# A change to a kernel

A Trainium2 kernel in raw Bass. Each change is traced through the code before it is run; then its result is given, and at the end why.

## The inputs

From the reference program:

~~~python
kernel_name = 'mk_perceiver_d2_seqx_r4_4034c3'
~~~

The reference program's inputs, by name, type and shape:

~~~text
x: float32 [2, 64, 1024]
ctx_4096: float32 [2, 1024, 1024]
L0_xattn_W_lin1: float32 [128, 512]
L0_xattn_b_lin1: float32 [128]
L0_xattn_W_lin2: float32 [128, 512]
L0_xattn_b_lin2: float32 [128]
L0_xattn_W_conv1: float32 [64, 128]
L0_xattn_W_conv2: float32 [128, 128]
L0_xattn_W_conv3: float32 [64, 256]
L0_attn_wq: float32 [1024, 1024]
L0_attn_wk: float32 [1024, 1024]
L0_attn_wv: float32 [1024, 1024]
L0_attn_wo: float32 [1024, 1024]
L0_ffn_W_base: float32 [1024, 1024]
L0_ffn_b_base: float32 [1024]
L0_ffn_W_gate: float32 [8, 1024]
L0_ffn_W_thr: float32 [1024]
L0_ffn_b_thr: float32 [1]
L0_ffn_A_w: float32 [8, 16, 1024]
L0_ffn_B_w: float32 [8, 1024, 16]
L1_xattn_Wq: float32 [1024, 4096]
L1_xattn_Wk: float32 [1024, 512]
L1_xattn_Wv: float32 [1024, 512]
L1_xattn_Wo: float32 [4096, 1024]
L1_attn_wq: float32 [4096, 1024]
L1_attn_wk: float32 [1024, 1024]
L1_attn_wv: float32 [1024, 1024]
L1_attn_wo: float32 [1024, 4096]
L1_ffn_router_weight: float32 [64, 1024]
L1_ffn_router_bias: float32 [64]
L1_ffn_expert_bias: float32 [64, 1024]
~~~

## The kernel

This version passes the check below. Parts that the changes do not touch are left out, as marked.

~~~python
from contextlib import ExitStack
import concourse.bass as bass
from concourse import mybir
F32 = mybir.dt.float32
F16 = mybir.dt.float16
I32 = mybir.dt.int32
U32 = mybir.dt.uint32
ALU = mybir.AluOpType
ACT = mybir.ActivationFunctionType
AX = mybir.AxisListType
P = 128
B, C, N = 2, 64, 1024
NBLK = N // P
METHODS = 4
KW = 10
# ... lines 16 to 20 left out
HALF = BP // 2
# ... lines 22 to 28 left out
KT = N // P
KV = N + C
CHUNK = 4096
SLOTS = 3
CTX_OPEN = 28
ARENA = 19616
H0 = 2
WEIGHTS = (["aq0", "aq1", "ak0", "ak1", "av0", "av1", "ao0", "ao1", "base0", "base1"]
           + [f"xq{i}" for i in range(8)] + ["xk", "xv"] + [f"xo{i}" for i in range(8)]
           + [f"sq{i}" for i in range(8)] + ["sk0", "sk1", "sv0", "sv1"] + [f"so{i}" for i in range(8)])
# ... lines 39 to 45 stand in the diff
KVT = 9
SPLIT_FROM = WEIGHTS.index("base0")
SPLIT = WEIGHTS[SPLIT_FROM:]
PARTS = 4
PART = CHUNK // PARTS
WSCALE = 256.0
def build(nc, a, out):
    ctx = ExitStack()
    with ctx:
        def sb(name, shape, dt):
            return ctx.enter_context(nc.sbuf_tensor(name, shape, dt))
        def sem(name):
            return ctx.enter_context(nc.semaphore(name))
        def dram(name, shape, dt=F32):
            return nc.dram_tensor(name, shape, dt, kind="Internal").ap()
        x = sb("x", [P, N], F32)
        ident = sb("ident", [P, P], F32)
# ... lines 63 to 113 left out
        def place(n, *dims):
            lo = spot[0]
            spot[0] += n
            assert spot[0] <= ARENA, spot[0]
            return arena[:, lo:lo + n]
        def heads(ap, n):
            return ap.rearrange("p (h n) -> p h n", n=n)
# ... lines 121 to 123 left out
        aq, ak, av, rot = place(N), place(N), place(N), place(N)
# ... lines 125 to 128 left out
        wgate = place(KT * GATES).rearrange("p (k n) -> p k n", k=KT)
        lora_b, bbase = place(N), place(N)
        gates, lora, loraT, bthr = place(GATES + 1), place(P), place(P), place(1)
        spot[0] = common
        sq = place(4 * N)
        soT = heads(sq, P)
        xqT = place(4 * N).rearrange("p (b h n) -> p b h n", b=B, h=32)
        sqT = heads(arena[:, common + 4 * N:common + 8 * N], P)
        shared = spot[0]
        vlat = place(512)
        xp = place(2 * KV).rearrange("p (k n) -> p k n", k=2)
# ... lines 140 to 147 stand in the diff
        wroute = place(KT * 64).rearrange("p (k n) -> p k n", k=KT)
        ebias, rbias = place(N), place(64)
        route = place(5 * 64).rearrange("p (k n) -> p k n", k=5)
        rT = place(P)
        xqTs = xqT.rearrange("p b h n -> p (b h n)").bitcast(F16).rearrange("p (z b h n) -> p z b h n", z=2, b=B, h=32)
        vlats = vlat.bitcast(F16).rearrange("p (z n) -> p z n", z=2)
        xpTs = xpT.rearrange("p k t n -> p k (t n)").bitcast(F16).rearrange("p k (z t n) -> p k z t n", z=2, t=KVT)
        soTs = sq.bitcast(F16).rearrange("p (z h n) -> p z h n", z=2, h=32)
        gsum = sb("gsum", [P, 2, 4, 4], F32)
        xsum = sb("xsum", [P, 2, 8], F32)
# ... lines 158 to 183 left out
        hTs = wlin[:].rearrange("p w l n -> p (w l n)").bitcast(F16).rearrange("p (z k n) -> p z k n", z=2, k=KT)
# ... lines 185 to 194 left out
        ps_s = ctx.enter_context(nc.psum_tensor("ps_s", [P, 2, 2, 512], F32))
        ps_pt = ctx.enter_context(nc.psum_tensor("ps_pt", [P, 2, 512], F32))
        ps_o = ctx.enter_context(nc.psum_tensor("ps_o", [P, 512], F32))
        ps_vh = ctx.enter_context(nc.psum_tensor("ps_vh", [P, 512], F32))
# ... lines 199 to 204 left out
        y_ps = (ps_vh[:], ps_f)
        x_bank = (ps_o, ps_vh)
        proj_bank = (ps_o[:], ps_h)
        keys_d = dram("keys_d", (64, P))
        feat_d = [dram(f"feat_d{l}", (P, N)) for l in range(2)]
        sorted_d = [dram(f"sorted_d{r}", (METHODS * N, C)) for r in range(RUNS)]
        names = ("xk_lo xk_hi ctx0_lo ctx0_hi xv_in ctx1_in ctx2_in ctx3_in x_in ident_in coord_in const_in vchain minmax_ready minmax_all pow_ready pow_done ln_ready feat_out0 "
                 "keyT_ps keycol_ready keys_out keyrow_in keyrow_free rank_ready fnT_ps fnT_ev "
                 "fsr_in fsT_ps fsT_ev fc_in fh_ready wp_ps wp_ev c16_ready c32_ready hc_ps hc_ready "
                 "counted key_ready fsp_ready stats_ready ctx_ps ctx_ev "
                 "wp_low xt_ready s_done y_done t_done att_done hrow_ev o_done row_max sub_done exp_done row_sum recip_ready norm_done "
# ... lines 216 to 224 stand in the diff
        slot_in = [sem(f"slot_in{i}") for i in range(SLOTS)]
        ctx_place = {"xk": ring[:, 0, :], "ctx0": ring[:, 2, :], "xv": ring[:, 1, :],
                     "ctx1": vals[:, NBLK:2 * NBLK, :].rearrange("p k n -> p (k n)"),
                     "ctx2": arena[:, fs_off:fs_off + CHUNK], "ctx3": ring[:, 2, :]}
        SPLITS = ["xk", "ctx1", "xv", "ctx2", "ctx3"]
        spare_at = {"xk": hc_off, "xv": mx_off, "ctx1": fsr_off, "ctx2": fsr_off + N, "ctx3": o_off}
# ... lines 231 to 252 left out
        def split_parts(nm):
            c = SPLIT.index(nm)
            if c < SPLIT.index("xo0"):
                lo = high_spot + CHUNK // 2 * (c % 2)
                high = arena[:, lo:lo + CHUNK // 2]
            elif nm == "xo0":
                high = arena[:, 0:CHUNK // 2]
            else:
                high = keysT[:].rearrange("p h n -> p (h n)")[:, CHUNK // 2 * (c % 4):CHUNK // 2 * (c % 4 + 1)]
            slot = ring[:, loads[nm][0], :]
            low = slot.bitcast(F16).rearrange("p (q z n) -> p q z n", q=PARTS, z=2)[:, :, 0, :]
            return high.bitcast(F16).rearrange("p (q n) -> p q n", q=PARTS), low, slot.rearrange("p (q n) -> p q n", q=PARTS)
# ... lines 265 to 292 left out
        def _(sp):
            def first_parts(part):
                for nm in FIRST[0:2]:
                    c = slice(CHUNK // 2 * part, CHUNK // 2 * (part + 1))
                    sp.dma_start(ctx_place[nm][:, c], a["wstream"][stream_row[nm]][:, c]).then_inc(S[f"{nm}_{('lo', 'hi')[part]}"], 16)
            sp.dma_start(coord, a["coords"]).then_inc(S["coord_in"], 16)
            sp.dma_start(x[:], a["x"]).then_inc(S["x_in"], 16)
            sp.dma_start(ident[:], a["ident"]).then_inc(S["ident_in"], 16)
            first_parts(0)
            for dst, src in ((lower[:], "lower"),
# ... lines 303 to 305 left out
                sp.dma_start(dst, a[src]).then_inc(S["const_in"], 16)
# ... lines 307 to 318 left out
            def centres_in(r):
# ... lines 320 to 329 left out
                for t in range(2):
                    for h in range(2):
                        src = feat_d[layer]
# ... lines 333 to 401 left out
        def xt_body(pool, u):
# ... lines 403 to 410 left out
            for f in range(2):
# ... lines 412 to 415 left out
                dst = xt[:, u % 2, :, KW * HALF * f:KW * HALF * (f + 1)].rearrange("p t (n k) -> p t n k", k=KW)
# ... lines 417 to 422 left out
        def _(pool):
# ... lines 424 to 475 left out
            def split_kv(lo, hi):
                for i in range(lo, hi):
                    raw, low, high = kv_tile(i)
                    if i:
                        pool.wait_ge(S["kv_split"], i)
                    nc.gpsimd.tensor_copy(kv_tmp, raw).then_inc(S["kv_hi"], 1)
                    pool.wait_ge(S["kv_hi"], i + 1)
                    nc.gpsimd.tensor_tensor(low, raw, kv_tmp, ALU.subtract).then_inc(S["kv_lo"], 1)
                    pool.wait_ge(S["kv_lo"], i + 1)
                    nc.gpsimd.tensor_copy(high, kv_tmp).then_inc(S["kv_split"], 1)
# ... lines 486 to 532 left out
        def sorted_transposes(pe, r, q):
# ... lines 534 to 542 left out
            for k in range(4):
                src = fsp[r][:, 4 * h + k, 128 * t:128 * t + 128]
# ... lines 545 to 547 left out
        def _(pe):
# ... lines 549 to 593 left out
            def scores(u, par, layer):
# ... lines 595 to 605 left out
                for half in range(2):
# ... lines 607 to 609 left out
                    for g in range(4):
                        for k in range(2):
                            for j in range(4):
# ... lines 613 to 615 left out
                                for hb in range(2):
                                    xs = xt[64 * hb:64 * hb + 64, par, k, TROWS * a:TROWS * (a + 1)]
                                    c0 = 32 * (2 * g + k)
# ... lines 619 to 621 left out
            def values(u, par, layer, i):
# ... lines 623 to 629 left out
                bank = y_bank[i % 2]
                for jj in range(per):
                    a = per * i + jj
                    for hl in range(2):
                        for qd in (0, 2, 1, 3):
                            hb, k = divmod(qd, 2)
# ... lines 636 to 647 left out
            def attend(u, par, layer):
# ... lines 649 to 653 left out
                for g in range(4):
                    for j in range(4):
                        a, c0 = tile_at(layer, g, j), P * g + 32 * j
# ... lines 657 to 734 left out
            norms = [0]
            def transpose_tokens(n):
                for h in range(2):
                    pe.wait_ge(S["hn_ready"], 2 * n + h + 1)
                    for k in range(4):
                        mm = nc.tensor.transpose(ps_pt[:, h, k * P:(k + 1) * P], hn[:, (4 * h + k) * P:(4 * h + k + 1) * P], ident[:])
                    mm.then_inc(S["hT_ps"], 1)
                norms[0] = n
            def token_tiles():
                for k in range(KT):
                    if k % 4 == 0:
                        pe.wait_ge(S["hT_ev"], 2 * min(norms[0], 2) + k // 4 + 1)
# ... lines 747 to 753 stand in the diff
                w = chunk(pe, nm)
                bank = bank_for(nm)
                for k in token_tiles():
                    mm = nc.tensor.matmul(bank, hT[:, k, :], w[:, k, :], start=k == 0, stop=k == KT - 1)
                mm.then_inc(S["proj_ps"], 1)
            def split_terms(nm, stationary, emit):
                c = SPLIT.index(nm)
                high, low, _ = split_parts(nm)
                for part in range(PARTS):
                    pe.wait_ge(S["wide_lo"], PARTS * c + part + 1)
                    emit(part, stationary[0], high[:, part], True)
                    emit(part, stationary[0], low[:, part], True)
                pe.wait_ge(S["hT_lo"], 2 * norms[0])
                for part in range(PARTS):
                    emit(part, stationary[1], high[:, part], False)
            def project_split(nm):
                bank = bank_for(nm)
                pe.wait_ge(S["hT_hi"], 2 * norms[0])
                count = [0]
                def emit(part, l, w, first):
                    for k in range(2 * part, 2 * part + 2):
                        count[0] += 1
                        mm = nc.tensor.matmul(bank, l[:, k, :], w[:, 512 * (k % 2):512 * (k % 2) + 512],
                                              start=count[0] == 1, stop=count[0] == 3 * KT)
# ... lines 778 to 783 stand in the diff
                    mm = nc.tensor.matmul(bank[:, 0:cols], hT[:, k, :], w[:, k, :], start=k == 0, stop=k == KT - 1)
# ... lines 785 to 795 stand in the diff
                mm.then_inc(S["turn_ps"], 1)
            def group_scores(n):
                if n >= 2:
                    pe.wait_ge(S["g_masked"], n - 1)
                bank = ps_s[:, 0, n % 2]
# ... lines 801 to 816 left out
            def group_outputs(n):
                pe.wait_ge(S["g_tev"], n + 1)
                if n >= AGROUPS + 2:
                    pe.wait_ge(S["g_olo"], n - 1 - AGROUPS)
                elif n >= 2:
                    pe.wait_ge(S["g_oev"], n - 1)
                bank = proj_bank[n % 2]
# ... lines 824 to 833 left out
            def output_split(names, j):
                c = SPLIT.index(names[j])
                high, low, _ = split_parts(names[j])
                last = j == len(names) - 1
                for h, k in [(h, k) for h in range(2) for k in range(4)] if last else [(h, k) for k in range(4) for h in range(2)]:
                    pe.wait_ge(S["wide_lo"], PARTS * c + k + 1)
# ... lines 840 to 844 left out
                    if last and (h, k) == (0, 3):
                        mm.then_inc(S["y0_ps"], 1)
                mm.then_inc(S["y_ps"] if last else S["w_used"], 1)
            def output_chunk(names, j, oT):
# ... lines 849 to 853 left out
                for h, k in [(h, k) for h in range(2) for k in range(4)] if last else [(h, k) for k in range(4) for h in range(2)]:
# ... lines 855 to 857 left out
                    if last and (h, k) == (0, 3):
                        mm.then_inc(S["y0_ps"], 1)
                mm.then_inc(S["y_ps"] if last else S["w_used"], 1)
            def groups(lo, hi, names, oT, values):
                per = (hi - lo) // len(names)
                def map_chunk(n):
                    if n >= lo and (n - lo) % per == per - 1:
                        pe.wait_ge(*((S["g_olo"], n + 1 - AGROUPS) if n >= AGROUPS else (S["g_oev"], n + 1)))
# ... lines 866 to 869 left out
                pe.wait_ge(S["proj_ev"], PROJ.index(values) + 1)
# ... lines 871 to 885 left out
            pe.wait_ge(S["turn_ev"], 4)
# ... lines 887 to 890 left out
            for h in range(2):
                pe.wait_ge(S["hT_hi"], 2 * norms[0])
                count = [0]
                def emit(part, l, w, first):
                    for k in range(2 * part, 2 * part + 2):
                        count[0] += 1
                        mm = nc.tensor.matmul(y_ps[h], l[:, k, :], w[:, 512 * (k % 2):512 * (k % 2) + 512],
                                              start=count[0] == 1, stop=False, skip_group_check=True)
                        if count[0] == 3 * KT:
                            mm.then_inc(S["w_used"], 1)
                split_terms(f"base{h}", (hTs[:, 0], hTs[:, 1]), emit)
            pe.wait_ge(S["gate_ready"], 1)
            nc.tensor.transpose(ps_pt[:, 0, 0:P], lora, ident[:]).then_inc(S["gateT_ps"], 1)
            pe.wait_ge(S["gateT_ev"], 1)
            for h in range(2):
                nc.tensor.matmul(y_ps[h], loraT, lora_b[:, 512 * h:512 * h + 512], start=False, stop=True, skip_group_check=True)\
# ... lines 907 to 931 stand in the diff
                if n >= 2:
                    pe.wait_ge(S["t_exp"], n - 1)
                else:
                    pe.wait_ge(S["x_ready"], 2)
                qh, ql = (xqTs[:, z, b, 8 * h + 2 * g:8 * h + 2 * g + 2, :].rearrange("p h n -> p (h n)") for z in range(2))
                for i, (l, part) in enumerate(((qh, 1), (qh, 0), (ql, 1))):
# ... lines 938 to 941 left out
                mm.then_inc(S["t_s"], 1)
            def tail_scores(c):
                if c >= 2:
                    pe.wait_ge(S["tail_ev"], c - 1)
                for n in range(8 * c, 8 * c + 8):
                    b, h, g = n // 16, n // 4 % 4, n % 4
                    qh, ql = (xqTs[:, z, b, 8 * h + 2 * g:8 * h + 2 * g + 2, :].rearrange("p h n -> p (h n)") for z in range(2))
                    for i, (l, part) in enumerate(((qh, 1), (qh, 0), (ql, 1))):
                        lo = 2 * N + 64 * part
                        mm = nc.tensor.matmul(x_bank[c % 2][:, 64 * (n % 8):64 * (n % 8) + 64], l, keys16[:, h, b, lo:lo + 64],
# ... lines 952 to 958 stand in the diff
                    if j == 2 and n >= 2:
                        pe.wait_ge(S["t_olo"], n - 1)
                    for k in range(4 * j, min(4 * j + 4, KVT)):
                        lo, hi = k * P, min(k * P + P, KV)
                        if k == KVT - 1 and n >= XTILES // 2:
                            lo = hi - P
                        dst = ps_pt[:, j, (k % 4) * P:(k % 4 + 1) * P] if j < 2 else x_bank[n % 2][0:hi - lo, P:2 * P]
                        mm = nc.tensor.transpose(dst, xp[:, n % 2, lo:hi], ident[:])
                    mm.then_inc(S["t_t"], 1)
            def x_outputs(n):
                b, h, g = n // 16, n // 4 % 4, n % 4
                hb = slice(h * P, (h + 1) * P)
                pe.wait_ge(S["t_plo"], 3 * n + 3)
                for k in range(KVT):
                    if k < KVT - 1:
                        (vl, vh), (ph, pl) = (vals16[:, NBLK * b + k, 512 * z:512 * z + 512] for z in range(2)), (xpTs[:, n % 2, z, k, :] for z in range(2))
# ... lines 975 to 1007 stand in the diff
            small_product("route", wroute, 64)
            pe.wait_ge(S["route_ready"], 1)
            nc.tensor.transpose(ps_pt[0:64, 0, 0:P], route[:, 4, :], ident[:]).then_inc(S["routeT_ps"], 1)
            pe.wait_ge(S["routeT_ev"], 1)
            for h in range(2):
                mm = nc.tensor.matmul(y_ps[h], rT[0:64, :], ebias[0:64, 512 * h:512 * h + 512], start=True, stop=True)
            mm.then_inc(S["y_ps"], 1)
        @block.scalar
        def _(act):
            for h in range(2):
                act.wait_ge(S["fnT_ps"], h + 1)
                nc.scalar.copy(fn[:, 4 * h:4 * h + 4, :], ps_f.rearrange("p (k c) -> p k c", k=4)).then_inc(S["fnT_ev"], 1)
            def ctx_out(lo, hi):
                for g in range(lo, hi):
                    c, j = divmod(g, 8)
                    act.wait_ge(S["ctx_ps"], g + 1)
                    if j < 4:
                        lo_ = (c // 2) * KV + (c % 2) * 512
                        dst = keysT[:, j, lo_:lo_ + 512]
                    else:
                        dst = vals[:, 4 * c + j - 4, :]
                    if c == 0:
                        nc.scalar.copy(dst, ctx_bank(g)).then_inc(S["ctx_ev"], 1)
                    else:
                        nc.scalar.activation(dst, ctx_bank(g), ACT.Copy, scale=1.0 / WSCALE).then_inc(S["ctx_ev"], 1)
# ... lines 1033 to 1040 left out
            def sorted_out(r, q):
# ... lines 1042 to 1045 left out
                nc.scalar.copy(fs[r % 2][:, t, 5 + 512 * h:5 + 512 * h + 512], sorted_bank(r, q)).then_inc(S["fsT_ev"], 1)
            def high_parts(lo, hi):
                for n in range(lo, hi):
                    nm, k = SPLITS[n // KT], n % KT
                    if k == 0:
                        if nm[0] == "c":
                            act.wait_ge(S[nm + "_in"], 16)
                        act.wait_ge(S["ctx_ps"], 4 if nm == "xk" else 8 if nm == "xv" else 1)
                        if nm == "ctx3":
                            act.wait_ge(S["keyT_ps"], 1)
                        if nm[0] == "x":
                            w = ctx_place[nm]
                            nc.scalar.activation(w, w, ACT.Copy, scale=WSCALE).then_inc(S["scaled"], 1)
                            act.wait_ge(S["scaled"], 1 + (nm == "xv"))
                    if k >= 2:
                        act.wait_ge(S["lo_done"], n - 1)
                    nc.scalar.copy(pair(nm, k)[0], raw_tile(nm, k)).then_inc(S["hi_done"], 1)
            done = 0
            for g in range(CTX_OPEN - 1):
                ctx_out(g, g + 1)
                if g == 4:
                    act.wait_ge(S["keyT_ps"], 1)
                    nc.scalar.copy(keycol, ps_f[0:64, 0:P]).then_inc(S["keycol_ready"], 1)
# ... lines 1069 to 1102 left out
            def exponentials(u):
                act.wait_ge(S["sub_done"], u + 1)
                pr = p_sb[:, u % 2, :, 0:TROWS]
                nc.scalar.activation(pr, pr, ACT.Exp, scale=0.125).then_inc(S["exp_done"], 1)
            def probs_out(u):
# ... lines 1108 to 1110 left out
                nc.scalar.copy(pt_sb, pt_bank).then_inc(S["pt_ev"], 1)
            def rows_out(u):
# ... lines 1113 to 1116 left out
                nc.scalar.copy(h_sb[:, 0:w], h_bank[:, 0:w]).then_inc(S["hrow_ev"], 1)
# ... lines 1118 to 1142 left out
            def tokens_out(n):
                if n < 2 or n == 4:
                    for h in range(2):
                        act.wait_ge(S["hT_ps"], 2 * n + h + 1)
                        nc.scalar.copy(hT[:, 4 * h:4 * h + 4, :], heads(ps_pt[:, h], P)).then_inc(S["hT_ev"], 1)
                if n in (1, 2, 3):
                    for h in range(2):
                        act.wait_ge(S["hT_ps"], 2 * n + h + 1)
                        nc.scalar.copy(hTs[:, 0, 4 * h:4 * h + 4, :], heads(ps_pt[:, h], P)).then_inc(S["hT_hi"], 1)
            def split_high(nm, lo=0, hi=PARTS):
                s, v = loads[nm]
                high, _, raw = split_parts(nm)
# ... lines 1155 to 1158 left out
                for q in range(lo, hi):
                    nc.scalar.activation(high[:, q], raw[:, q], ACT.Copy, scale=WSCALE).then_inc(S["wide_hi"], 1)
            def proj_out(nm, dst, rows=P):
                g = PROJ.index(nm)
                act.wait_ge(S["proj_ps"], g + 1)
                w = dst.shape[-1] if len(dst.shape) == 2 else 512
# ... lines 1165 to 1170 stand in the diff
                    nc.scalar.copy(dst, src).then_inc(S["proj_ev"], 1)
            def turn_out(nm, dst):
                n = TURNS.index(nm)
                act.wait_ge(S["turn_ps"], n + 1)
                src = ps_pt[:, n % 2]
                src = src.rearrange("p (h b n) -> p h b n", h=4, b=B) if len(dst.shape) == 4 else heads(src, P)
                nc.scalar.copy(dst, src).then_inc(S["turn_ev"], 1)
            def group_exp(n, scale):
# ... lines 1179 to 1184 left out
            def group_turn_out(n):
# ... lines 1186 to 1188 left out
                nc.scalar.copy((gpT if n < AGROUPS else spT)[:, n % 2], heads(ps_pt[:, n % 2], P)).then_inc(S["g_tev"], 1)
            def group_out(n):
                act.wait_ge(S["g_pv"], n + 1)
                if n < AGROUPS:
                    q = slice(64 * (n % 2), 64 * (n % 2) + 64)
                    dst = aoT[q, 4 * (n // 2):4 * (n // 2) + 4, :]
                    src = heads(proj_bank[n % 2][q, :], P)
                else:
                    dst = soTs[:, 0, 4 * (n - AGROUPS):4 * (n - AGROUPS) + 4, :]
                    src = heads(proj_bank[n % 2], P)
                nc.scalar.copy(dst, src).then_inc(S["g_oev"], 1)
# ... lines 1200 to 1225 left out
            proj_out("gates", gates[:, 0:GATES])
            act.wait_ge(S["gate_max"], 1)
            nc.scalar.activation(tiny[:, 8:16], gates[:, 128:136], ACT.Exp, bias=tiny[:, 1:2], accum_out=tiny[:, 2:3])
            nc.scalar.activation(tiny[:, 4:5], tiny[:, 3:4], ACT.Exp, scale=-1.0).then_inc(S["gate_exp"], 1)
            split_high("xq0")
            act.wait_ge(S["gateT_ps"], 1)
            nc.scalar.copy(loraT, ps_pt[:, 0, 0:P]).then_inc(S["gateT_ev"], 1)
# ... lines 1233 to 1243 stand in the diff
            def x_exp(n):
# ... lines 1245 to 1250 stand in the diff
                nc.scalar.activation(xp[:, k, N:KV], xtail[:, n, :], ACT.Exp, bias=xsum[:, k, 3:4],
                                     scale=root, accum_out=xsum[:, k, 5:6]).then_inc(S["t_exp"], 1)
            def x_turn_out(n):
                for j in range(3):
                    m = 3 * n + j
                    if j == 0 and n >= 2:
                        act.wait_ge(S["t_pv"], n - 1)
                    act.wait_ge(S["t_t"], m + 1)
                    if j < 2:
                        nc.scalar.copy(xpTs[:, n % 2, 0, 4 * j:4 * j + 4, :], heads(ps_pt[:, j], P)).then_inc(S["t_tev"], 1)
# ... lines 1261 to 1271 stand in the diff
            tail_out(0)
            x_exp(0)
# ... lines 1274 to 1284 stand in the diff
                split_high(f"xo{i}")
            split_high("sq0")
# ... lines 1287 to 1304 stand in the diff
            act.wait_ge(S["route_max"], 1)
            nc.scalar.activation(route[:, 1, :], route[:, 1, :], ACT.Exp, bias=tiny[:, 1:2], accum_out=tiny[:, 2:3])\
                .then_inc(S["route_exp"], 1)
            act.wait_ge(S["routeT_ps"], 1)
            nc.scalar.copy(rT[0:64, :], ps_pt[0:64, 0, 0:P]).then_inc(S["routeT_ev"], 1)
        @block.vector
        def _(dve):
            chain = [0]
            def link(ins):
                chain[0] += 1
                ins.then_inc(S["vchain"], 1)
                dve.wait_ge(S["vchain"], chain[0])
# ... lines 1317 to 1340 left out
            V.tensor_scalar(f0, x[:], small[:, 0:1], small[:, 2:3], ALU.subtract, ALU.mult).then_inc(S["ln_ready"], 1)
# ... lines 1342 to 1362 left out
            for bit in range(9, 0, -1):
                low = (1 << bit) - 1
# ... lines 1365 to 1386 left out
            sv = spread.rearrange("p i m n -> p (i m n)")
# ... lines 1388 to 1480 left out
            def run_output(r):
                layer, b = divmod(r, B)
                O = OUTC[layer]
                if layer:
                    dve.wait_ge(S["fsp_ready"], RUNS if b else 1)
                    raw, dst = arena[:, mxw[r]:mxw[r] + N], f2[b]
# ... lines 1487 to 1573 left out
            def split_low(nm, lo=0, hi=PARTS):
                c = SPLIT.index(nm)
                high, low, raw = split_parts(nm)
# ... lines 1577 to 1585 left out
            def layer_norm(n):
                for h in range(2):
                    c = slice(512 * h, 512 * h + 512)
                    if n:
                        dve.wait_ge(S["y_ps"] if h else S["y0_ps"], n)
                        if n == 1:
                            V.tensor_tensor(x[:, c], x[:, c], y_ps[h], ALU.add).then_inc(S["x_ready"] if h else S["x_half"], 1)
                        else:
                            V.scalar_tensor_tensor(x[:, c], y_ps[h], 1.0 / WSCALE, x[:, c], ALU.mult, ALU.add)\
                                .then_inc(S["x_ready"] if h else S["x_half"], 1)
                        dve.wait_ge(S["x_ready"] if h else S["x_half"], n)
# ... lines 1597 to 1606 left out
            def group_max(n, mask, scale):
# ... lines 1608 to 1617 left out
                V.tensor_scalar(gsum[:, k, 1, :], gsum[:, k, 0, :], -scale, None, ALU.mult).then_inc(S["g_negmax"], 1)
            def group_recip(n):
                dve.wait_ge(S["g_exp"], n + 1)
                V.reciprocal(gsum[:, n % 2, 3, :], gsum[:, n % 2, 2, :]).then_inc(S["g_recip"], 1)
            def group_low(n):
                dve.wait_ge(S["g_oev"], n + 1)
                z = [soTs[:, i, 4 * (n - AGROUPS):4 * (n - AGROUPS) + 4, :] for i in range(2)]
                V.tensor_tensor(z[1], heads(proj_bank[n % 2], P), z[0], ALU.subtract).then_inc(S["g_olo"], 1)
# ... lines 1626 to 1643 left out
            for i, v in enumerate((aq, ak)):
                dve.wait_ge(S["proj_ev"], 2 * i + 2)
# ... lines 1646 to 1653 left out
                V.tensor_tensor(v3, v3, r3, ALU.add).then_inc(S["rope_ready"], 1)
                dve.wait_ge(S["rope_ready"], i + 1)
# ... lines 1656 to 1662 left out
            dve.wait_ge(S["proj_ev"], PROJ.index("gates") + 1)
            link(V.tensor_reduce(tiny[:, 0:1], gates[:, 128:136], AX.X, ALU.max))
            link(V.tensor_scalar(tiny[:, 1:2], tiny[:, 0:1], -1.0, None, ALU.mult))
            V.tensor_tensor(tiny[:, 3:4], gates[:, 136:137], bthr, ALU.add).then_inc(S["gate_max"], 1)
            dve.wait_ge(S["gate_exp"], 1)
# ... lines 1668 to 1670 left out
            link(V.tensor_scalar(tiny[:, 7:8], tiny[:, 7:8], 0.125, None, ALU.mult))
            link(V.tensor_scalar(tiny[:, 8:16], tiny[:, 8:16], tiny[:, 5:6], tiny[:, 7:8], ALU.mult, ALU.subtract))
            link(V.tensor_scalar(tiny[:, 8:16], tiny[:, 8:16], 0.0, None, ALU.max))
            link(V.tensor_reduce(tiny[:, 16:17], tiny[:, 8:16], AX.X, ALU.add))
            link(V.tensor_scalar(tiny[:, 17:18], tiny[:, 16:17], 0.0, None, ALU.is_equal))
            link(V.tensor_tensor(tiny[:, 18:19], tiny[:, 16:17], tiny[:, 17:18], ALU.add))
            link(V.reciprocal(tiny[:, 19:20], tiny[:, 18:19]))
            link(V.tensor_scalar(tiny[:, 24:32], tiny[:, 8:16], tiny[:, 19:20], 2.0 * WSCALE, ALU.mult, ALU.mult))
            V.tensor_tensor(heads(lora, 16), heads(gates[:, 0:128], 16), tiny[:, 24:32].unsqueeze(2).broadcast_to([P, 8, 16]),
                            ALU.mult).then_inc(S["gate_ready"], 1)
# ... lines 1681 to 1707 stand in the diff
                dve.wait_ge(S["t_s"], n + 1)
                link(V.tensor_reduce(xsum[:, k, 0:1], ps_s[:, k].rearrange("p g n -> p (g n)"), AX.X, ALU.max))
                V.tensor_scalar(xsum[:, k, 3:4], xsum[:, k, 0:1], tailmax[:, n:n + 1], -root, ALU.max, ALU.mult)\
                    .then_inc(S["t_max"], 1)
            def tail_max(c):
# ... lines 1713 to 1724 stand in the diff
            for c in range(1, 4):
# ... lines 1726 to 1732 stand in the diff
                    if j < 2:
                        z = [xpTs[:, n % 2, i, 4 * j:4 * j + 4, :] for i in range(2)]
                        src = heads(ps_pt[:, j], P)
                    else:
                        q = slice(64 * (n // 16), 64 * (n // 16) + 64)
                        z = [xpTs[q, n % 2, i, 8, :] for i in range(2)]
                        src = x_bank[n % 2][q, P:2 * P]
                    V.tensor_tensor(z[1], src, z[0], ALU.subtract).then_inc(S["t_plo"], 1)
            def x_low(n):
                b, h, g = n // 16, n // 4 % 4, n % 4
# ... lines 1743 to 1759 stand in the diff
            layer_norm(3)
            tokens_low(3)
            for c in range(SPLIT.index("sq1"), SPLIT.index("so0")):
                split_low(SPLIT[c])
            dve.wait_ge(S["late2_in"], LATE2)
            groups(AGROUPS, AGROUPS + SGROUPS, samebatch, root, [f"so{i}" for i in range(8)])
            layer_norm(4)
            dve.wait_ge(S["proj_ev"], PROJ.index("route") + 1)
            link(V.tensor_tensor(route[:, 1, :], route[:, 0, :], rbias, ALU.add))
            link(V.tensor_reduce(tiny[:, 0:1], route[:, 1, :], AX.X, ALU.max))
            V.tensor_scalar(tiny[:, 1:2], tiny[:, 0:1], -1.0, None, ALU.mult).then_inc(S["route_max"], 1)
# ... lines 1771 to 1778 left out
            dve.wait_ge(S["y_ps"], 5)
# ... lines 1780 to 1856 left out
~~~

## The check

Each version is built for the chip and then run in the instruction-level simulator with its race detector on. The run must end, and the outputs must be finite and agree with the reference within bounds. A version can fail by a data race, a semaphore race, a deadlock, NaN or inf, wrong values, a read of memory that it has not written, or a refusal by the build. The simulator fills memory that was never written with NaN and refuses most reads of bytes that still belong to an earlier tile.

## Change 1, to the kernel above

~~~diff
--- before.py
+++ after.py
@@ -39,7 +39,8 @@
 PROJ = (["aq0", "aq1", "ak0", "ak1", "av0", "av1", "gates"] + [f"xq{i}" for i in range(8)] + ["xk", "xv"]
         + [f"sq{i}" for i in range(8)] + ["sk0", "sk1", "sv0", "sv1", "route"])
 GATES = 128 + 8 + 1
-TURNS = (["aq0", "aq1", "ak0", "ak1"] + [f"xq{i}" for i in range(8)] + [f"sq{i}" for i in range(8)] + ["sk0", "sk1"])
+TURNS = ["aq0", "aq1", "ak0", "ak1"]
+LOWED = [f"xq{i}" for i in range(8)] + ["xk", "xv"]
 AGROUPS = 4
 SGROUPS = 8
 XTILES = 32
@@ -140,8 +141,9 @@
         xpT = place(2 * KVT * P).rearrange("p (k t n) -> p k t n", k=2, t=KVT)
         xtail = heads(place(XTILES * 64), 64)
         tailmax = place(XTILES)
+        xrow = place(2 * P).rearrange("p (k n) -> p k n", k=2)
         spot[0] = shared
-        sk, sv, skT = place(N), place(N), heads(place(N), P)
+        sv, skT = place(N), heads(place(N), P)
         sp_ = place(2 * 512).rearrange("p (k h n) -> p k h n", k=2, h=4)
         spT = place(2 * 512).rearrange("p (k h n) -> p k h n", k=2, h=4)
         samebatch = place(P)
@@ -216,9 +218,9 @@
                  "y_ev pt_ev h_read feat_ready feat_out h3_ps x1_ready x_ready out_done "
                  "late_in late2_in hn_ready hT_ps hT_ev scaled hi_done lo_done w_used proj_ps proj_ev rope_ready turn_ps turn_ev "
                  "g_s g_masked g_max g_negmax g_exp g_recip g_norm g_t g_tev g_pv g_oev tail_ps tail_ev tail_max "
-                 "t_s t_max t_exp t_norm t_t t_tev t_pv t_oev y0_ps y_ps x_half gate_max gate_exp gate_ready gateT_ps gateT_ev "
+                 "t_s t_max t_exp t_t t_tev t_pv t_oev y0_ps y_ps x_half gate_max gate_exp gate_ready gateT_ps gateT_ev "
                  "route_max route_exp route_ready routeT_ps routeT_ev dchain "
-                 "wide_hi wide_lo hT_hi hT_lo t_olo g_olo kv_hi kv_lo kv_split xq_lo lat_lo t_plo t_recip").split()
+                 "wide_hi wide_lo hT_hi hT_lo t_olo g_olo kv_hi kv_lo kv_split proj_lo t_plo t_recip t_row_ev t_ot").split()
         S = {n: sem(n) for n in names}
         scattered = [sem(f"scattered{r}") for r in range(RUNS)]
         g01_in = [sem(f"g01_in{b}") for b in range(B)]
@@ -747,7 +749,9 @@
                     yield k
             def bank_for(nm):
                 g = PROJ.index(nm)
-                if g >= 2:
+                if g >= 2 and PROJ[g - 2] in LOWED:
+                    pe.wait_ge(S["proj_lo"], LOWED.index(PROJ[g - 2]) + 1)
+                elif g >= 2:
                     pe.wait_ge(S["proj_ev"], g - 1)
                 return proj_bank[g % 2]
             def project_tokens(nm):
@@ -778,6 +782,24 @@
                         if count[0] == 3 * KT:
                             mm.then_inc(S["proj_ps"], 1)
                 split_terms(nm, (hTs[:, 0], hTs[:, 1]), emit)
+            def project_turned(nm):
+                bank = bank_for(nm)
+                pe.wait_ge(S["hT_hi"], 2 * norms[0])
+                high, low, _ = split_parts(nm)
+                for d in range(4):
+                    out = bank[:, d * P:(d + 1) * P]
+                    for k in range(KT):
+                        c0 = 512 * (k % 2) + d * P
+                        if d == 0 and k % 2 == 0:
+                            pe.wait_ge(S["wide_lo"], PARTS * SPLIT.index(nm) + k // 2 + 1)
+                        nc.tensor.matmul(out, high[:, k // 2, c0:c0 + P], hTs[:, 0, k, :], start=k == 0, stop=False)
+                        nc.tensor.matmul(out, low[:, k // 2, c0:c0 + P], hTs[:, 0, k, :], start=False, stop=False)
+                    if d == 0:
+                        pe.wait_ge(S["hT_lo"], 2 * norms[0])
+                    for k in range(KT):
+                        c0 = 512 * (k % 2) + d * P
+                        mm = nc.tensor.matmul(out, high[:, k // 2, c0:c0 + P], hTs[:, 1, k, :], start=False, stop=k == KT - 1)
+                mm.then_inc(S["proj_ps"], 1)
             def small_product(nm, w, cols):
                 bank = bank_for(nm)
                 for k in token_tiles():
@@ -785,11 +807,8 @@
                 mm.then_inc(S["proj_ps"], 1)
             def turn(nm, src):
                 n = TURNS.index(nm)
-                pe.wait_ge(S["proj_ev"] if nm[0] != "a" else S["rope_ready"],
-                           PROJ.index(nm) + 1 if nm[0] != "a" else 1 + ("ak" in nm))
-                if nm[:2] == "xq" and int(nm[2:]) >= 2:
-                    pe.wait_ge(S["xq_lo"], int(nm[2:]) - 1)
-                elif n >= 2:
+                pe.wait_ge(S["rope_ready"], 1 + ("ak" in nm))
+                if n >= 2:
                     pe.wait_ge(S["turn_ev"], n - 1)
                 for k in range(4):
                     mm = nc.tensor.transpose(ps_pt[:, n % 2, k * P:(k + 1) * P], src[:, k * P:(k + 1) * P], ident[:])
@@ -907,25 +926,10 @@
                     .then_inc(S["y_ps"] if h else S["y0_ps"], 1)
             transpose_tokens(2)
             for i in range(8):
-                project_split(f"xq{i}")
-                if i:
-                    turn(f"xq{i - 1}", sq[:, 512 * (i - 1):512 * i])
-            turn("xq7", sq[:, 512 * 7:512 * 8])
-            bank = bank_for("xk")
-            high, low, _ = split_parts("xk")
-            for h in range(4):
-                for k in range(KT):
-                    if h == 0:
-                        pe.wait_ge(S["wide_lo"], PARTS * SPLIT.index("xk") + k // 2 + 1)
-                    c0 = 512 * (k % 2) + h * P
-                    wh, wl = high[:, k // 2, c0:c0 + P], low[:, k // 2, c0:c0 + P]
-                    for i, (l, r) in enumerate(((wh, hTs[:, 0, k, :]), (wh, hTs[:, 1, k, :]), (wl, hTs[:, 0, k, :]))):
-                        mm = nc.tensor.matmul(bank[:, h * P:(h + 1) * P], l, r, start=(k, i) == (0, 0), stop=(k, i) == (KT - 1, 2))
-            mm.then_inc(S["proj_ps"], 1)
+                project_turned(f"xq{i}")
+            project_turned("xk")
             project_split("xv")
-            pe.wait_ge(S["proj_ev"], PROJ.index("xv") + 1)
-            pe.wait_ge(S["lat_lo"], 2)
-            pe.wait_ge(S["xq_lo"], 8)
+            pe.wait_ge(S["proj_lo"], len(LOWED))
             pe.wait_ge(S["kv_split"], 32)
             def x_scores(n):
                 b, h, g = n // 16, n // 4 % 4, n % 4
@@ -952,7 +956,7 @@
                                               start=i == 0, stop=i == 2)
                 mm.then_inc(S["tail_ps"], 1)
             def x_turn(n):
-                pe.wait_ge(S["t_norm"], n + 1)
+                pe.wait_ge(S["t_exp"], n + 1)
                 for j in range(3):
                     if n:
                         pe.wait_ge(S["t_plo"], 3 * n - 2 + j)
@@ -975,33 +979,34 @@
                     else:
                         q = slice(64 * b, 64 * b + 64)
                         (vh, vl), (ph, pl) = (vlats[q, z, :] for z in range(2)), (xpTs[q, n % 2, z, k, :] for z in range(2))
-                    for i, (l, r) in enumerate(((vh, ph), (vh, pl), (vl, ph))):
-                        mm = nc.tensor.matmul(x_bank[n % 2][:, 0:P], l[:, hb], r, start=(k, i) == (0, 0), stop=(k, i) == (KVT - 1, 2))
+                    for i, (l, r) in enumerate(((ph, vh), (ph, vl), (pl, vh))):
+                        mm = nc.tensor.matmul(x_bank[n % 2][:, 0:P], l, r[:, hb], start=(k, i) == (0, 0), stop=(k, i) == (KVT - 1, 2))
                 mm.then_inc(S["t_pv"], 1)
             tail_scores(0)
             x_scores(0)
             x_scores(1)
             for c in range(1, 4):
                 tail_scores(c)
-            for n in range(XTILES):
-                x_turn(n)
+            def x_out_turn(n):
+                pe.wait_ge(S["t_row_ev"], n + 1)
+                nc.tensor.transpose(x_bank[n % 2][:, 2 * P:3 * P], xrow[:, n % 2, :], ident[:]).then_inc(S["t_ot"], 1)
+            for n in range(XTILES + 2):
+                if n >= 2:
+                    x_out_turn(n - 2)
+                if n < XTILES:
+                    x_turn(n)
                 if n + 2 < XTILES:
                     x_scores(n + 2)
-                x_outputs(n)
+                if 1 <= n <= XTILES:
+                    x_outputs(n - 1)
             pe.wait_ge(S["t_olo"], XTILES)
             for j in range(8):
                 output_chunk([f"xo{i}" for i in range(8)], j, soT)
             transpose_tokens(3)
-            for i in range(8):
-                project_split(f"sq{i}")
-                if i:
-                    turn(f"sq{i - 1}", sq[:, 512 * (i - 1):512 * i])
-            turn("sq7", sq[:, 512 * 7:512 * 8])
-            for nm in ("sk0", "sk1", "sv0"):
-                project_split(nm)
-            turn("sk0", sk[:, 0:512])
-            turn("sk1", sk[:, 512:N])
-            pe.wait_ge(S["turn_ev"], len(TURNS))
+            for nm in [f"sq{i}" for i in range(8)] + ["sk0", "sk1"]:
+                project_turned(nm)
+            project_split("sv0")
+            pe.wait_ge(S["proj_ev"], PROJ.index("sk1") + 1)
             groups(AGROUPS, AGROUPS + SGROUPS, [f"so{i}" for i in range(8)], soT, "sv1")
             transpose_tokens(4)
             pe.wait_ge(S["late2_in"], LATE2)
@@ -1165,6 +1170,8 @@
                 src = proj_bank[g % 2][0:rows, 0:w]
                 if len(dst.shape) == 4:
                     src = src.rearrange("p (h b n) -> p h b n", h=dst.shape[1], b=dst.shape[2])
+                elif len(dst.shape) == 3:
+                    src = heads(src, dst.shape[2])
                 if nm in SPLIT:
                     nc.scalar.activation(dst, src, ACT.Copy, scale=1.0 / WSCALE).then_inc(S["proj_ev"], 1)
                 else:
@@ -1233,11 +1240,8 @@
             tokens_out(2)
             split_high("xq1")
             for i in range(8):
-                proj_out(f"xq{i}", sq[:, 512 * i:512 * i + 512])
-                if i:
-                    turn_out(f"xq{i - 1}", xqTs[:, 0, :, 4 * (i - 1):4 * i, :].rearrange("p b h n -> p h b n"))
+                proj_out(f"xq{i}", xqTs[:, 0, :, 4 * i:4 * i + 4, :].rearrange("p b h n -> p h b n"))
                 split_high(SPLIT[SPLIT.index("xq0") + i + 2])
-            turn_out("xq7", xqTs[:, 0, :, 28:32, :].rearrange("p b h n -> p h b n"))
             proj_out("xk", keys16[:, :, :, 2 * N + 64:2 * N + 128])
             proj_out("xv", vlats[:, 0, :])
             root = float(P) ** -0.5
@@ -1245,6 +1249,7 @@
                 act.wait_ge(S["t_max"], n + 1)
                 if n >= 2:
                     act.wait_ge(S["t_t"], 3 * n - 3)
+                    act.wait_ge(S["t_recip"], n - 1)
                 k = n % 2
                 nc.scalar.activation(xp[:, k, 0:N], ps_s[:, k].rearrange("p g n -> p (g n)"), ACT.Exp, bias=xsum[:, k, 3:4],
                                      scale=root, accum_out=xsum[:, k, 4:5])
@@ -1261,11 +1266,16 @@
                     else:
                         q = slice(64 * (n // 16), 64 * (n // 16) + 64)
                         nc.scalar.copy(xpTs[q, n % 2, 0, 8, :], x_bank[n % 2][q, P:2 * P]).then_inc(S["t_tev"], 1)
+            def x_rows_out(n):
+                act.wait_ge(S["t_pv"], n + 1)
+                act.wait_ge(S["t_recip"], n + 1)
+                nc.scalar.activation(xrow[:, n % 2, :], x_bank[n % 2][:, 0:P], ACT.Copy, scale=xsum[:, n % 2, 7:8])\
+                    .then_inc(S["t_row_ev"], 1)
             def x_out(n):
                 b, h, g = n // 16, n // 4 % 4, n % 4
-                act.wait_ge(S["t_pv"], n + 1)
+                act.wait_ge(S["t_ot"], n + 1)
                 h0 = 8 * h + 2 * g
-                nc.scalar.copy(soTs[:, 0, h0:h0 + 2, 64 * b:64 * b + 64], heads(x_bank[n % 2][:, 0:P], 64)).then_inc(S["t_oev"], 1)
+                nc.scalar.copy(soTs[:, 0, h0:h0 + 2, 64 * b:64 * b + 64], heads(x_bank[n % 2][:, 2 * P:3 * P], 64)).then_inc(S["t_oev"], 1)
             def tail_out(c):
                 act.wait_ge(S["tail_ps"], c + 1)
                 nc.scalar.copy(xtail[:, 8 * c:8 * c + 8, :], heads(x_bank[c % 2][:], 64)).then_inc(S["tail_ev"], 1)
@@ -1274,11 +1284,15 @@
             for c in range(1, 4):
                 tail_out(c)
             act.wait_ge(S["tail_ev"], 4)
-            for n in range(XTILES):
-                x_turn_out(n)
+            for n in range(XTILES + 2):
+                if n >= 2:
+                    x_out(n - 2)
                 if n + 1 < XTILES:
                     x_exp(n + 1)
-                x_out(n)
+                if n < XTILES:
+                    x_turn_out(n)
+                if 1 <= n <= XTILES:
+                    x_rows_out(n - 1)
                 if 4 <= n < 4 + PARTS:
                     split_high("xo0", n - 4, n - 3)
             for i in range(1, 8):
@@ -1287,18 +1301,13 @@
             tokens_out(3)
             split_high("sq1")
             for i in range(8):
-                proj_out(f"sq{i}", sq[:, 512 * i:512 * i + 512])
-                if i:
-                    turn_out(f"sq{i - 1}", sqT[:, 4 * (i - 1):4 * i, :])
+                proj_out(f"sq{i}", sqT[:, 4 * i:4 * i + 4, :])
                 split_high(SPLIT[SPLIT.index("sq0") + i + 2])
-            turn_out("sq7", sqT[:, 28:32, :])
-            proj_out("sk0", sk[:, 0:512])
+            proj_out("sk0", skT[:, 0:4, :])
             split_high("sv0")
-            proj_out("sk1", sk[:, 512:N])
+            proj_out("sk1", skT[:, 4:8, :])
             split_high("sv1")
             proj_out("sv0", sv[:, 0:512])
-            turn_out("sk0", skT[:, 0:4, :])
-            turn_out("sk1", skT[:, 4:8, :])
             groups(AGROUPS, AGROUPS + SGROUPS, root, "sv1", sv[:, 512:N], [f"so{i}" for i in range(8)])
             tokens_out(4)
             proj_out("route", route[:, 0, :])
@@ -1681,27 +1690,24 @@
             split_low("xq0")
             layer_norm(2)
             tokens_low(2)
-            def x_query_low(i):
-                n = TURNS.index(f"xq{i}")
-                dve.wait_ge(S["turn_ev"], n + 1)
-                z = [xqTs[:, j, :, 4 * i:4 * i + 4, :].rearrange("p b h n -> p h b n") for j in range(2)]
-                V.tensor_tensor(z[1], ps_pt[:, n % 2].rearrange("p (h b n) -> p h b n", h=4, b=B), z[0], ALU.subtract)\
-                    .then_inc(S["xq_lo"], 1)
-            def latents_low(nm):
+            def project_low(nm):
                 g = PROJ.index(nm)
                 dve.wait_ge(S["proj_ev"], g + 1)
+                src = proj_bank[g % 2].rearrange("p (h b n) -> p h b n", h=4, b=B)
                 if nm == "xk":
                     z = [keys16[:, :, :, lo:lo + 64] for lo in (2 * N + 64, 2 * N)]
-                    src = proj_bank[g % 2].rearrange("p (h b n) -> p h b n", h=4, b=B)
+                elif nm == "xv":
+                    z, src = [vlats[:, j, :] for j in range(2)], proj_bank[g % 2]
                 else:
-                    z, src = [vlats[:, j, :] for j in range(2)], proj_bank[g % 2]
-                V.scalar_tensor_tensor(z[1], src, 1.0 / WSCALE, z[0], ALU.mult, ALU.subtract).then_inc(S["lat_lo"], 1)
+                    i = int(nm[2:])
+                    z = [xqTs[:, j, :, 4 * i:4 * i + 4, :].rearrange("p b h n -> p h b n") for j in range(2)]
+                V.scalar_tensor_tensor(z[1], src, 1.0 / WSCALE, z[0], ALU.mult, ALU.subtract).then_inc(S["proj_lo"], 1)
             split_low("xq1")
             for i in range(8):
+                project_low(f"xq{i}")
                 split_low(SPLIT[SPLIT.index("xq0") + i + 2])
-                x_query_low(i)
-            latents_low("xk")
-            latents_low("xv")
+            project_low("xk")
+            project_low("xv")
             root = float(P) ** -0.5
             def x_max(n):
                 k = n % 2
@@ -1713,12 +1719,13 @@
                 dve.wait_ge(S["tail_ev"], c + 1)
                 V.tensor_reduce(tailmax[:, 8 * c:8 * c + 8], xtail[:, 8 * c:8 * c + 8, :], AX.X, ALU.max)\
                     .then_inc(S["tail_max"], 1)
-            def x_norm(n):
+            def x_recip(n):
                 k = n % 2
                 dve.wait_ge(S["t_exp"], n + 1)
                 link(V.tensor_tensor(xsum[:, k, 6:7], xsum[:, k, 4:5], xsum[:, k, 5:6], ALU.add))
-                link(V.reciprocal(xsum[:, k, 7:8], xsum[:, k, 6:7]))
-                V.tensor_scalar(xp[:, k, :], xp[:, k, :], xsum[:, k, 7:8], None, ALU.mult).then_inc(S["t_norm"], 1)
+                if n >= 2:
+                    dve.wait_ge(S["t_row_ev"], n - 1)
+                V.reciprocal(xsum[:, k, 7:8], xsum[:, k, 6:7]).then_inc(S["t_recip"], 1)
             tail_max(0)
             dve.wait_ge(S["tail_max"], 1)
             x_max(0)
@@ -1726,7 +1733,6 @@
                 tail_max(c)
             dve.wait_ge(S["tail_max"], 4)
             x_max(1)
-            x_norm(0)
             def x_probs_low(n):
                 for j in range(3):
                     dve.wait_ge(S["t_tev"], 3 * n + j + 1)
@@ -1743,17 +1749,17 @@
                 h0 = 8 * h + 2 * g
                 dve.wait_ge(S["t_oev"], n + 1)
                 z = [soTs[:, i, h0:h0 + 2, 64 * b:64 * b + 64] for i in range(2)]
-                V.tensor_tensor(z[1], heads(x_bank[n % 2][:, 0:P], 64), z[0], ALU.subtract).then_inc(S["t_olo"], 1)
-            x_probs_low(0)
-            for n in range(1, XTILES):
-                x_norm(n)
-                if n + 1 < XTILES:
-                    x_max(n + 1)
-                x_probs_low(n)
-                x_low(n - 1)
+                V.tensor_tensor(z[1], heads(x_bank[n % 2][:, 2 * P:3 * P], 64), z[0], ALU.subtract).then_inc(S["t_olo"], 1)
+            for n in range(XTILES + 2):
+                if n >= 2:
+                    x_low(n - 2)
+                if n < XTILES:
+                    x_recip(n)
+                    x_probs_low(n)
+                if n + 2 < XTILES:
+                    x_max(n + 2)
                 if 8 <= n < 8 + PARTS:
                     split_low("xo0", n - 8, n - 7)
-            x_low(XTILES - 1)
             for i in range(1, 8):
                 split_low(f"xo{i}")
             split_low("sq0")
~~~

### Trace

1. The hunks in order.
   - Constants: `TURNS` shrinks to four names; `LOWED` lists xq0-7, xk, xv.
   - Arena: `xrow` (256 columns) is added after `tailmax`; `sk` goes, so `sv`, `skT` and their followers move down 1024.
   - Names: `t_norm`, `xq_lo`, `lat_lo` go; `proj_lo`, `t_row_ev`, `t_ot` come.
   - `bank_for`: waits `proj_lo` when the bank's last user is in `LOWED`.
   - `project_turned`: new, writes transposed products into `proj_bank`.
   - `turn`: waits reduced.
   - PE projections: xq, xk, sq, sk use `project_turned`.
   - `x_turn`: `t_norm` becomes `t_exp`.
   - `x_outputs`: operands swapped, rows on partitions; `x_out_turn` writes `x_bank[:, 2P:3P]`; the PE loop is skewed.
   - ACT: 3-D `proj_out`; direct `xqTs`/`sqT`/`skT` destinations; `x_exp` waits `t_recip`; `x_rows_out`, `x_out` and the loop change.
   - DVE: `project_low`, `x_recip`, `x_low` and the loop change.

2. Does the arena still fit? The x side after `shared` is 512 + 2176 + 2304 + 2048 + 32 + 256 = 7328 columns. With `sq` and `xqT`, 8192, the total is `common` + 15520, so `common` may be at most 4096. The lines that set `common` are left out. Four placed N-wide tiles, 4096, would just reach 19616, which the assert allows. No refusal can be shown.

3. Is `project_turned` correct? For d=0 it computes `high^T @ hTs[:,0]`, `low^T @ hTs[:,0]`, then `high^T @ hTs[:,1]`: 24 matmuls into columns 0:128. Each d has one start at k=0 and one stop at the last k. The Trainium skill's PSUM page says a start clears bits over the whole bank, not data; the groups run one after another, so an earlier finished d keeps its sums. The `wide_lo` waits at d=0 for k=0,2,4,6 cover all four parts before d=1. This closes with `if d == 0 and k % 2 == 0`.

4. Can a projection bank be overwritten before the low part is read? For xq2, g-2 is xq0, so PE waits `proj_lo` 1, produced by `project_low("xq0")` after `proj_ev`. xq0 and xq1 follow av1 and gates through `proj_ev`. sq0 follows xk, `proj_lo` 9; sk0 follows sq6 through `proj_ev`. Before x work PE waits `proj_lo` 10. DVE adds exactly eight, then xk, then xv, in `LOWED` order. No collision here.

5. Are the new x results right? `ph` is [keys, rows] as stationary and `vh[:, hb]` is [keys, 128], giving rows by dimensions. `x_rows_out` scales by a per-row reciprocal, the transpose returns dimensions by rows, and `x_out` reads 2P:3P. Unnormalised exponentials are at most about 1, since the bias is minus the scaled maximum. For k=8 both operands take the same half `q`. `xrow` is written before `t_row_ev`, which gates its reader. The values fit.

6. Does the skewed pipeline deadlock? Trip n=5: PE `x_out_turn(3)` needs `t_row_ev` 4, from ACT trip 4. `x_turn(5)` needs `t_exp` 6 (ACT trip 4), `t_plo` 13-15 (DVE trip 4), and `t_olo` 4. That last comes from DVE `x_low(3)` after ACT `x_out(3)` after `t_ot` 4, already issued in this trip. ACT `x_exp(6)` needs `t_max` 7, `t_t` 15, `t_recip` 5, all from trip 4. DVE `x_max(7)` needs `t_s` 8, from PE trip 5. Trips 0 and 1 skip the output turn; trips 32 and 33 drain it. No cycle.

7. Are the statistics safe? `x_recip(n)` overwrites slot 7 after `t_row_ev` n-1, the read of tile n-2. `x_exp(n)` overwrites slots 4 and 5 after `t_recip` n-1. Slot 3 is rewritten after `t_s`, itself behind `t_exp` n-1. `xp` is rewritten after `t_t` 3n-3. All of these close.

8. Steady-state bank sharing at n=5, `x_bank[1]`: `x_out_turn(3)` follows the ACT row read. The `P:2P` transpose follows `t_olo` 4, hence both readers of 2P:3P. `x_outputs(5)` follows `t_plo` 18. ACT and DVE alternate through `t_oev` and `t_tev`. Ordered.

9. What did `t_norm` carry on the first trip? Formerly `x_norm(0)` stood after `tail_max(1..3)`, `tail_max` >= 4 and `x_max(1)`. Since `tail_max(c)` waits `tail_ev` c+1, `t_norm` 1 implied `tail_ev` 4, meaning all tail copies had left both banks. The new line is `pe.wait_ge(S["t_exp"], n + 1)`, that is `t_exp` 1 for n=0. ACT issues `tail_out(0)`, `x_exp(0)`, and only then `tail_out(1)`, `tail_out(2)`, `tail_out(3)`. So `t_exp` 1 covers none of the last three copies.

10. Do other PE waits cover them? `tail_scores(2)` waits `tail_ev` 1 and `tail_scores(3)` waits `tail_ev` 2. In `x_turn(0)`, `if n:` and `n >= 2` both skip. At j=2 PE transposes into `x_bank[0][0:64, P:2P]`, which is `ps_o`. ACT's `tail_out(2)` reads all of `x_bank[0]`, gated only by `tail_ps` 3, and its completion is `tail_ev` 3. PE has waited for no more than 2. The write and the read of columns 128:256 are therefore unordered, on two engines, in one bank. The PSUM page of the Trainium skill names simultaneous access to a bank and quadrant by two engines a collision.

11. Is a later guard possible? `act.wait_ge(S["tail_ev"], 4)` is on ACT and does protect `x_turn(1)`, because `x_exp(1)` stands behind it. It cannot hold `x_turn(0)`. The eight `ps_pt` transposes before j=2 give time only, and no semaphore.

12. Weighing: the projection and steady-state changes hold. The first x tile lost the ordering after `tail_out(2)` whatever the schedule, although an actual time overlap depends on latencies. A detector that judges by ordering should report `ps_o` between the PE transpose and the ACT copy. The forecast is a data race.

Verdict before the run: it fails with a data race (chance of passing: 8 in 100).

### Result

The version was refused by the build.

~~~text
AssertionError: scalar_tensor_tensor: in1 lowers to [[39232, 128], [64, 4], [2048, 2], [1, 64]], which has 3 free dimensions of more than one element; the compiler back end takes at most two besides the partition dimension (contiguous dimensions merge: slice or rearrange the operand so that they do, or issue one scalar_tensor_tensor per outer index) (the compiler back end: "ScalarTensorTensor instruction requires 2D or 3D inputs")
  line 1860, in kernel: build(nc, args, out)
  line 1319, in build: @block.vector
  line 1707, in _: project_low(f"xq{i}")
  line 1704, in project_low: V.scalar_tensor_tensor(z[1], src, 1.0 / WSCALE, z[0], ALU.mult, ALU.subtract).then_inc(S["proj_lo"], 1)
~~~

## Trying a fix

The build refuses `project_low("xq0")`. The in1 operand `z[0]` views `xqTs` as h, b, n: steps 64, 2048 and 1, counts 4, 2 and 64. Step 64 merges with neither neighbour in that order, so three free dimensions remain, where `scalar_tensor_tensor` takes two. The old `tensor_tensor` accepted this view; the switch to the three-operand form in `project_low` set off the refusal. `z[1]` has the same shape. The multiplication by `1.0 / WSCALE` must stay, so each batch index needs its own instruction, with one `proj_lo` increment per name, since `bank_for` counts names. The xk and xv operands are those of the old `latents_low`. The refusal also hid the race of steps 9 and 10: `x_turn(0)` lacks an order after `tail_out(2)`. PE must wait for `tail_ev` 4 before its loop.

~~~diff
--- before.py
+++ after.py
@@ -988,4 +988,5 @@
             for c in range(1, 4):
                 tail_scores(c)
+            pe.wait_ge(S["tail_ev"], 4)
             def x_out_turn(n):
                 pe.wait_ge(S["t_row_ev"], n + 1)
@@ -1702,4 +1703,6 @@
                     i = int(nm[2:])
                     z = [xqTs[:, j, :, 4 * i:4 * i + 4, :].rearrange("p b h n -> p h b n") for j in range(2)]
+                    V.scalar_tensor_tensor(z[1][:, :, 0, :], src[:, :, 0, :], 1.0 / WSCALE, z[0][:, :, 0, :], ALU.mult, ALU.subtract)
+                    z, src = [v[:, :, 1, :] for v in z], src[:, :, 1, :]
                 V.scalar_tensor_tensor(z[1], src, 1.0 / WSCALE, z[0], ALU.mult, ALU.subtract).then_inc(S["proj_lo"], 1)
             split_low("xq1")
~~~

With b fixed, the `xqTs` operands merge to 256 elements and the bank operand keeps two free dimensions. Vector order puts the first half before the increment on the second, so `proj_lo` still reaches 10. The `tail_ev` wait follows all four `tail_scores` calls and needs no `x_turn`, so it adds no cycle. The risk lies in left-out lines: `samebatch` and its followers moved 1024 columns down onto `xpT`, and their loads may have too weak a guard. Passing is more likely than not. Chance of passing: 70 in 100.

The patched version passed the check.

The run confirms that the split operand builds and that the whole patched version passes; it was not run on a chip, and neither hunk was tested alone. The patch cures the fault. "PE must wait for `tail_ev` 4" is too strong: count 3, at `if j == 2` for n = 0, covers `tail_out(2)`, and `x_turn(1)` already stands behind `tail_ev` 4 through `x_exp(1)`. Only part of "its followers" moved onto `xpT`: `rbias`, `route` and `rT` lie on `xtail`.

## Why change 1 failed

The limit stands in the build's message and belongs to `scalar_tensor_tensor`. In these operands, free dimensions merge when the outer step equals the inner step times the inner count. The removed `tensor_tensor` accepted the same view. For the hidden fault, a PSUM write needs a semaphore path from the other engine's last read. `t_norm` 1 carried that path before the change, and `t_exp` 1 does not.

On a chip. The build refuses this version, so no program exists and nothing reaches a chip.

The trace in hindsight. No step checked the operand of `V.scalar_tensor_tensor(z[1], src, 1.0 / WSCALE, z[0], ALU.mult, ALU.subtract)` in the `xq` branch. Step 4 treated `project_low` only as a source of `proj_lo` counts, and step 3 only checked the matmuls. The removed `V.tensor_tensor` line and the printed `rearrange` showed the change of opcode and the order of the dimensions; the limit itself stands only in the message.

The false statement in step 12 is that the projection changes hold: the `xq` branch does not build. Steps 9 to 11 hold: the printed code gives no order between `tail_out(2)` and `x_turn(0)`. No run showed it, because the build stopped first. The patched version has the wait, so its pass does not show what the check would have said without it.

To carry over. When a change gives `scalar_tensor_tensor` a permuted view, even one that `tensor_tensor` accepted, write out the step and count of each operand, merge contiguous dimensions, and check that at most two free dimensions remain.
